# A change to a kernel

A Trainium2 kernel in raw Bass. Each change is traced through the code before it is run; then its result is given, and at the end why.

## The inputs

From the reference program:

~~~python
kernel_name = 'mk_gnn_ffn_d1_gnn_r8_880d69'
~~~

The reference program's inputs, by name, type and shape:

~~~text
x: float32 [1250, 512]
src: int32 [20000]
dst: int32 [20000]
L0_gnn_W1: float32 [512, 512]
L0_gnn_b1: float32 [512]
L0_gnn_W2: float32 [512, 512]
L0_gnn_b2: float32 [512]
L0_ffn_router_w: float32 [8, 512]
L0_ffn_router_b: float32 [8]
L0_ffn_fc1_w: float32 [8, 2048, 512]
L0_ffn_fc1_b: float32 [8, 2048]
L0_ffn_fc2_w: float32 [8, 512, 1024]
L0_ffn_fc2_b: float32 [8, 512]
~~~

## The kernel

This version passes the check below. Parts that the changes do not touch are left out, as marked.

~~~python
from contextlib import ExitStack
import concourse.bass as bass
from concourse import mybir
# ... lines 4 to 9 stand in the diff
ACT = mybir.ActivationFunctionType
AX = mybir.AxisListType
P = 128
N = 1250
D = 512
EDGES = 20000
# ... lines 16 to 23 stand in the diff
HID = 1024
CH = 6
ACT_CHUNKS = (1, 3, 2, 4, 5)
CW = KD * D
MAXT = (TOP * N + (P - 1) * EX + EX) // P
MINT = -(-TOP * N // P)
EPS = 1e-5
NO_NODE = 4095
def build(nc, x, src, dst, W1, b1, W2, b2, rw, rb, wall, fc1b, fc2b, out):
    rows_dram = nc.dram_tensor("expert_rows", (( MAXT + 1) * P, D), F32).ap()
    y_dram = nc.dram_tensor("expert_out", ((MAXT + 1) * P, D), F32).ap()
    with ExitStack() as ctx:
        def sb(name, shape, dt, c=ctx):
            return c.enter_context(nc.sbuf_tensor(name, shape, dt))
        def sem(name):
            return ctx.enter_context(nc.semaphore(name))
# ... lines 40 to 52 stand in the diff
def graph_block(nc, outer, env):
    x, src, dst, W1, b1, W2, b2, rw, rb, wall, fc2b = (env[k] for k in (
        "x", "src", "dst", "W1", "b1", "W2", "b2", "rw", "rb", "wall", "fc2b"))
    ident, xres, raw, wts, slots, yslots, gstart, ps = (env[k] for k in (
        "ident", "xres", "raw", "wts", "slots", "yslots", "gstart", "ps"))
    raw_in, scattered, rows_dram, y_dram = env["raw_in"], env["scattered"], env["rows_dram"], env["y_dram"]
    with ExitStack() as ctx:
        def sb(name, shape, dt):
# ... lines 61 to 86 stand in the diff
        stat = sb("stat", [P, 6], F32)
        mv = sb("mv", [P, NT, 2], F32)
        sd = sb("sd", [P, NT], F32)
        rs = sb("rs", [P, NT], F32)
        deg = sb("deg", [P, NT], F32)
        dis = sb("dis", [P, NT], F32)
        t4 = sb("t4", [P, 4, NT], F32)
        ones_b = sb("ones_b", [P, P], BF16)
# ... lines 95 to 100 left out
        top = sb("top", [P, TOP, NT, EX], F32)
        mx = sb("mx", [P, 6, NT], F32)
        mem_b = sb("mem_b", [P, NT, EX], BF16)
        rank = sb("rank", [P, NT, EX], F32)
        e8 = sb("e8", [P, 6, EX], F32)
# ... lines 106 to 113 stand in the diff
        w2_in = sem("w2_in")
        consts_in = sem("consts_in")
        fc2b_in = sem("fc2b_in")
        zero_out = sem("zero_out")
        pool_made = sem("pool_made")
        flags_made = sem("flags_made")
        flags_summed = sem("flags_summed")
        ranges_made = sem("ranges_made")
        dve = sem("dve")
        var_made = sem("var_made")
        root_made = sem("root_made")
        xn_made = sem("xn_made")
        xnT_ps = sem("xnT_ps")
# ... lines 127 to 142 stand in the diff
        agg2_ps = sem("agg2_ps")
        agg2_out = sem("agg2_out")
        lg_ps = sem("lg_ps")
        mem_made = sem("mem_made")
        rank_ps = sem("rank_ps")
# ... lines 148 to 152 left out
        GROUPS = [(0, 512), (512, 1024), (1024, NP)]
        bank = lambda i: ps[:, i, :]
        flat = ps[:, :, :].rearrange("p b n -> p (b n)")
        block = ctx.enter_context(nc.Block())
        @block.sync
        def _(sp):
            sp.dma_start(dst_i[:, :], dst).then_inc(edges_in, 16)
            sp.dma_start(src_i[:, :], src).then_inc(edges_in, 16)
            xt = x[0:(NT - 1) * P, :].rearrange("(t p) d -> p t d", p=P)
            for i in range(3):
                sp.dma_start(xres[:, 3 * i:3 * i + 3, :], xt[:, 3 * i:3 * i + 3, :]).then_inc(x_in[i], 16)
            sp.dma_start(Wg[:, :, :], W1.rearrange("(k p) n -> p k n", p=P)).then_inc(w1_in, 16)
            sp.wait_ge(pool_made, 1)
            sp.dma_start(xres[0:TAIL, NT - 1, :], x[(NT - 1) * P:N, :]).then_inc(x_in[3], 16)
            sp.dma_start(b1c[:, :], b1).then_inc(consts_in, 16)
# ... lines 168 to 175 stand in the diff
                sp.dma_start(rows_dram[g * P:(g + 1) * P, :], zeros).then_inc(zero_out, 16)
            for g in range(MINT + 1, MAXT + 1):
# ... lines 178 to 185 stand in the diff
            def step(ins):
                nonlocal made
                made += 1
                ins.then_inc(pool_made, 1)
                pool.wait_ge(pool_made, made)
            step(pool.memset(xres[:, NT - 1, :], 0.0))
            step(pool.memset(eyez[:, :], 0.0))
            mid = eyez[:, NP - P:NP]
            step(pool.affine_select(out=mid, in_=mid, compare_op=ALU.not_equal, fill=1.0, base=0,
                                    pattern=[[-1, P]], channel_multiplier=1))
            step(pool.memset(ident[:, :], 0.0))
# ... lines 197 to 208 stand in the diff
                                    base=0, pattern=[[1, P]], channel_multiplier=-1))
            step(pool.memset(valid[:, :], 1.0))
            step(pool.affine_select(out=valid[:, :], in_=valid[:, :], compare_op=ALU.is_gt, fill=0.0,
                                    base=N, pattern=[[-P, NT]], channel_multiplier=-1))
            step(pool.iota(iota_e[:, :, :], pattern=[[0, NT], [1, EX]], base=-EX, channel_multiplier=0,
# ... lines 214 to 219 stand in the diff
                n = P if t < NT - 1 else TAIL
                for k in range(TOP):
                    pool.indirect_dma_start(
                        rows_dram, bass.IndirectOffsetOnAxis(slots[0:n, k, t:t + 1], 0),
                        xn1[0:n, t, :], None).then_inc(scattered, 16)
            pool.wait_ge(scattered, 16 * NT * TOP)
        @block.tensor
        def _(pe):
            pe.wait_ge(flags_made, 1)
            pe.wait_ge(pool_made, 6)
            for a in range(0, NT * ET, 512):
# ... lines 231 to 236 stand in the diff
                return tr
            for t in range(NT + 1):
                if t < NT:
                    pe.wait_ge(xn_made, t + 1)
                    if t >= 2:
                        pe.wait_ge(xnT_made, t - 1)
                    transposes(t, xn[:, t % 2, :], bank(6 + t % 2)).then_inc(xnT_ps, 1)
                if t >= 1:
# ... lines 245 to 247 left out
                    pe.wait_ge(xnT_made, s + 1)
                    if s >= 2:
                        pe.wait_ge(h_made, s - 1)
                    for k in range(KD):
                        mm = pe.matmul(bank(4 + s % 2), xnT[:, s % 2, k, :], Wg[:, k, :],
                                       start=(k == 0), stop=(k == KD - 1))
                    mm.then_inc(h_ps, 1)
# ... lines 255 to 262 stand in the diff
                    n = 3 * b + q
                    if n >= 2:
                        pe.wait_ge(ct_made, n - 1)
                    for k in range(4 * q, min(4 * q + 4, NT)):
                        tr = pe.transpose(bank(6 + n % 2)[:, (k % 4) * P:(k % 4 + 1) * P],
                                          Cs[:, k * P:(k + 1) * P], ident[:, :])
                    tr.then_inc(ct_ps, 1)
            for b in range(NT):
                o = flat[:, 1536 * (b % 2):1536 * (b % 2) + NP + 1]
                if b == 1:
                    pe.wait_ge(h_made, NT)
                if b >= 2:
                    pe.wait_ge(counts_out, b - 1)
                at = NP - P - b * P
# ... lines 277 to 345 stand in the diff
            for s in range(1, NT):
                mm = pe.matmul(bank(2)[:, s * EX:NT * EX], ones_b[:, :], mem[:, 0:(NT - s) * EX],
                               start=False, stop=(s == NT - 1), skip_group_check=True)
            for t in range(NT):
                mm = pe.matmul(bank(5)[:, 0:EX], ones_b[:, :], mem_b[:, t, :], start=(t == 0),
                               stop=(t == NT - 1))
            mm.then_inc(rank_ps, 1)
            pe.wait_ge(fc2b_in, 16)
            for t in range(NT):
# ... lines 355 to 359 left out
                if t >= 2:
                    pe.wait_ge(agg2_out, NT + t - 1)
                pe.matmul(bank(3 + t % 2), cwT[:, t, :], fc2b_sb, start=True, stop=True).then_inc(eb_ps, 1)
        @block.scalar
        def _(act):
# ... lines 365 to 368 left out
            for t in range(NT + 1):
# ... lines 370 to 372 left out
                if t < NT:
                    act.wait_ge(xnT_ps, t + 1)
                    if t >= 2:
                        act.wait_ge(h_ps, t - 1)
                    act.activation(xnT[:, t % 2, :, :].rearrange("p k n -> p (k n)"), bank(6 + t % 2),
                                   ACT.Copy).then_inc(xnT_made, 1)
                if t >= 1:
                    act.wait_ge(h_ps, t)
                    act.activation(h[:, t - 1, :], bank(4 + (t - 1) % 2), ACT.Copy).then_inc(h_made, 1)
            def ct_block(b):
                for q in range(3):
# ... lines 384 to 389 stand in the diff
            for b in range(NT):
                act.wait_ge(counts_ps, b + 1)
                if b >= 1:
                    ct_needed = 3 * b
                    act.wait_ge(ct_ps, ct_needed)
                act.activation(deg[:, b:b + 1], flat[:, 1536 * (b % 2) + NP:1536 * (b % 2) + NP + 1], ACT.Copy)
                act.activation(Cs[:, :], flat[:, 1536 * (b % 2):1536 * (b % 2) + NP], ACT.Copy)\
# ... lines 397 to 402 stand in the diff
            n = 0
            for lo, hi in GROUPS:
                for j in range(KD):
                    act.wait_ge(agg1_scaled, n + 1)
                    act.activation(h1T[:, j, lo:hi], h1T[:, j, lo:hi], ACT.Relu, bias=b1c[:, j:j + 1])\
                       .then_inc(h1T_made, 1)
                    n += 1
# ... lines 410 to 417 stand in the diff
                if m >= 2:
                    act.wait_ge(lg_ps, m - 1)
                act.activation(xnT[:, m % 2, :, :].rearrange("p k n -> p (k n)"), bank(6 + m % 2),
                               ACT.Copy).then_inc(xnT_made, 1)
            act.wait_ge(var_made, 6 + NT)
            act.activation(mx[:, 3, :], mx[:, 2, :], ACT.Exp).then_inc(root_made, 1)
            for t in range(NT):
                act.wait_ge(cwT_ps, t + 1)
                act.activation(cwT[:, t, :], bank(6 + t % 2)[0:EX, 0:P], ACT.Copy).then_inc(cwT_made, 1)
        @block.vector
        def _(v):
            done = 0
            def link(ins):
                nonlocal done
                done += 1
# ... lines 433 to 443 stand in the diff
                link(v.tensor_tensor(a, y, y, ALU.mult))
                link(v.tensor_tensor(b, a, var, ALU.mult))
                link(v.tensor_scalar(a, b, -0.5, 1.5, ALU.mult, ALU.add))
                link(v.tensor_tensor(y, y, a, ALU.mult))
            def stats(t):
                link(v.bn_stats(stat[:, :], xres[:, t, :]))
                link(v.bn_aggr(mv[:, t, :], stat[:, :]))
            for g in range(4):
                a, b = 3 * g, min(3 * g + 3, NT)
                v.wait_ge(x_in[g], 16)
                if g == 3:
                    v.wait_ge(pool_made, 1)
                for t in range(a, b):
                    stats(t)
                v.tensor_scalar(mv[:, a:b, 1], mv[:, a:b, 1], EPS, None, ALU.add).then_inc(var_made, 1)
                v.wait_ge(root_made, g + 1)
                rsqrt(rs[:, a:b], sd[:, a:b], mv[:, a:b, 1], t4[:, 0, a:b], t4[:, 1, a:b])
                for t in range(a, b):
                    if t >= 2:
# ... lines 463 to 517 stand in the diff
                    v.wait_ge(agg1_ps, n + 1)
# ... lines 519 to 524 stand in the diff
            link(f)
            v.wait_ge(h_ps, 2 * NT)
            for m in range(NT):
                v.wait_ge(agg2_ps, m + 1)
                f = v.scalar_tensor_tensor(xres[:, m, :], bank(3 + m % 2), dis[:, m:m + 1], xres[:, m, :],
                                           ALU.mult, ALU.add)
                f.then_inc(agg2_out, 1)
                v.wait_ge(agg2_out, m + 1)
                stats(m)
                v.tensor_scalar(mv[:, m, 1:2], mv[:, m, 1:2], EPS, None, ALU.add).then_inc(var_made, 1)
                v.wait_ge(var_made, 6 + m)
                v.wait_ge(root_made, 6 + m)
                rsqrt(rs[:, m:m + 1], sd[:, m:m + 1], mv[:, m, 1:2], t4[:, 0, m:m + 1], t4[:, 1, m:m + 1])
# ... lines 538 to 544 stand in the diff
            for k in range(TOP):
                link(v.tensor_reduce(mx[:, k, :], lg[:, :, :], AX.X, ALU.max))
                link(v.tensor_tensor(sc8[:, 0, :, :], lg[:, :, :], bc(mx[:, k, :]), ALU.is_equal))
                link(v.tensor_tensor(sc8[:, 1, :, :], sc8[:, 0, :, :], iota_e[:, :, :], ALU.mult))
                link(v.tensor_reduce(mx[:, 4, :], sc8[:, 1, :, :], AX.X, ALU.min))
                link(v.tensor_tensor(top[:, k, :, :], iota_e[:, :, :], bc(mx[:, 4, :]), ALU.is_equal))
                if k == 0:
                    link(v.scalar_tensor_tensor(lg[:, :, :], top[:, 0, :, :], -3.0e38, lg[:, :, :],
                                                ALU.mult, ALU.add))
            v.tensor_tensor(mx[:, 2, :], mx[:, 1, :], mx[:, 0, :], ALU.subtract).then_inc(var_made, 1)
            link(v.tensor_tensor(sc8[:, 0, :, :], top[:, 0, :, :], top[:, 1, :, :], ALU.add))
            v.tensor_tensor(mem_b[:, :, :], sc8[:, 0, :, :], bc(valid[:, :]), ALU.mult).then_inc(mem_made, 1)
            v.wait_ge(var_made, 6 + NT)
            v.wait_ge(root_made, 6 + NT)
            link(v.tensor_scalar(mx[:, 4, :], mx[:, 3, :], 1.0, None, ALU.add))
            link(v.reciprocal(wts[:, 0, :], mx[:, 4, :]))
            link(v.tensor_tensor(wts[:, 1, :], wts[:, 0, :], mx[:, 3, :], ALU.mult))
# ... lines 562 to 577 left out
            for k in range(TOP):
                link(v.tensor_tensor(sc8[:, 0, :, :], top[:, k, :, :], rank[:, :, :], ALU.mult))
                link(v.tensor_reduce(mx[:, 4, :], sc8[:, 0, :, :], AX.X, ALU.add))
                link(v.tensor_scalar(slots[:, k, :], mx[:, 4, :], 0.0, None, ALU.add))
                link(v.tensor_scalar(yslots[:, k, :], mx[:, 4, :], float(P), None, ALU.add))
            v.sem_inc(slots_made, 1)
            link(v.tensor_tensor(sc8[:, 0, :, :], top[:, 0, :, :], bc(wts[:, 0, :]), ALU.mult))
            link(v.tensor_tensor(sc8[:, 1, :, :], top[:, 1, :, :], bc(wts[:, 1, :]), ALU.mult))
            v.tensor_tensor(sc8[:, 0, :, :], sc8[:, 0, :, :], sc8[:, 1, :, :], ALU.add).then_inc(cw_made, 1)
            for t in range(NT):
                v.wait_ge(eb_ps, t + 1)
                v.tensor_tensor(xres[:, t, :], xres[:, t, :], bank(3 + t % 2), ALU.add).then_inc(agg2_out, 1)
def expert_block(nc, outer, env):
    wall, fc1b, out = env["wall"], env["fc1b"], env["out"]
    ident, xres, raw, wts, yslots, gstart, ps = (env[k] for k in (
        "ident", "xres", "raw", "wts", "yslots", "gstart", "ps"))
    raw_in, rows_dram, y_dram = env["raw_in"], env["rows_dram"], env["y_dram"]
    with ExitStack() as ctx:
        def sb(name, shape, dt):
# ... lines 597 to 602 stand in the diff
        xg = sb("xg", [P, D], F32)
        xhi = sb("xhi", [P, KD, P], F32R)
        xlo = sb("xlo", [P, KD, P], F32R)
        t1 = sb("t1", [P, 2, D], F32)
        sl = sb("sl", [P, 2, D], F32)
        a = sb("a", [P, 2, D], F32)
        ahi = sb("ahi", [P, 2, KD, P], F32R)
        alo = sb("alo", [P, 2, KD, P], F32R)
        ysb = sb("ysb", [P, D], F32)
# ... lines 612 to 637 left out
        bank = lambda i: ps[:, i, :]
# ... lines 639 to 643 left out
        def hi_ready(eng, e, c):
            if c == 0:
                eng.wait_ge(hi_dve, e + 1)
            else:
                eng.wait_ge(hi_act, (CH - 1) * e + ACT_CHUNKS.index(c) + 1)
# ... lines 649 to 653 left out
        def tiles(eng, e):
            first = eng.value_load(gstart[0:1, bass.ds(e, 1)], min_val=0, max_val=MAXT - 1)
            last = eng.value_load(gstart[0:1, bass.ds(e + 1, 1)], min_val=1, max_val=MAXT)
# ... lines 657 to 659 left out
        def _(sp):
# ... lines 661 to 665 left out
            with sp.Fori(0, EX - 1) as e:
                for c in range(CH):
                    hi_ready(sp, e, c)
                    sp.sem_inc(tick, 1)
                    lo_ready(sp, e, c)
                    sp.sem_inc(tick, 1)
                    sp.dma_start(raw[:, c, :], wall[bass.ds(e * CH + CH + c, 1), :, :]
                                 .rearrange("a p n -> (a p) n")).then_inc(raw_in[c], 16)
                sp.wait_ge(bias_free, e + 1)
                load_bias(e + 1)
            for t in range(NT):
                n = P if t < NT - 1 else TAIL
                sp.wait_ge(summed, TOP * (t + 1))
                sp.dma_start(out[t * P:t * P + n, :], xres[0:n, t, :]).then_inc(out_stored, 16)
            sp.wait_ge(out_stored, 16 * NT)
        @block.gpsimd
        def _(pool):
# ... lines 683 to 689 left out
            pool.sem_inc(tick, 1)
            for t in range(NT):
                n = P if t < NT - 1 else TAIL
                for k in range(TOP):
                    pool.indirect_dma_start(
                        yg[0:n, t, k, :], None, y_dram,
                        bass.IndirectOffsetOnAxis(yslots[0:n, k, t:t + 1], 0)).then_inc(got[t], 16)
        @block.tensor
        def _(pe):
            def transposes(to, of):
                for k in range(KD):
                    tr = pe.transpose(to[:, k * P:(k + 1) * P], of[:, k * P:(k + 1) * P], ident[:, :])
                return tr
# ... lines 703 to 705 left out
            pe.sem_inc(fc1_ps, 1)
            def product(o, hi, lo, c, e=None, part=(0, 3 * KD), start=True, stop=True):
                steps = [(k, l, w) for l, w in ((hi, whi), (lo, whi), (hi, wlo)) for k in range(KD)]
                for n in range(*part):
# ... lines 710 to 714 left out
                    mm = pe.matmul(o, l[:, k, :], w[:, c, k, :], start=start and n == 0,
                                   stop=stop and n == len(steps) - 1)
                return mm
            with pe.Fori(0, EX) as e:
                first, last = tiles(pe, e)
                with pe.Fori(first, last) as g:
# ... lines 721 to 726 left out
                    product(bank(0), xhi, xlo, 0, e, (KD, 3 * KD)).then_inc(fc1_ps, 1)
# ... lines 728 to 731 left out
                    product(bank(3), xhi, xlo, 3, e, (KD, 3 * KD)).then_inc(fc1_ps, 1)
# ... lines 733 to 746 left out
        def _(act):
# ... lines 748 to 750 left out
            def store_y(g):
                act.wait_ge(y_ps, g + 1)
                act.activation(ysb[:, :], bank(Y), ACT.Copy).then_inc(y_out, 1)
# ... lines 754 to 763 left out
            with act.Fori(0, EX) as e:
                for c in ACT_CHUNKS:
                    if c == 4:
                        first, last = tiles(act, e)
                        act.wait_ge(y_ps, first + 1)
                    act.wait_ge(raw_in[c], 16 * e + 16)
                    act.activation(chunk(whi, c), raw[:, c, :], ACT.Copy).then_inc(hi_act, 1)
                with act.Fori(first, last) as g:
# ... lines 772 to 782 left out
                    act.sem_inc(tick, 1)
# ... lines 784 to 786 left out
            act.sem_inc(tick, 1)
        @block.vector
        def _(v):
            def lower_x(n):
                v.wait_ge(xhi_made, n)
                v.tensor_tensor(xlo[:, :, :].rearrange("p k n -> p (k n)"), bank(XT),
                                xhi[:, :, :].rearrange("p k n -> p (k n)"), ALU.subtract).then_inc(xlo_made, 1)
            lower_x(1)
            with v.Fori(0, EX) as e:
                v.wait_ge(raw_in[0], 16 * e + 16)
                v.tensor_copy(chunk(whi, 0), raw[:, 0, :]).then_inc(hi_dve, 1)
                for c in range(3):
# ... lines 799 to 801 left out
                    v.tensor_tensor(chunk(wlo, c), raw[:, c, :], chunk(whi, c), ALU.subtract).then_inc(lo_dve, 1)
                first, last = tiles(v, e)
                with v.Fori(first, last) as g:
                    def gate(q):
                        v.wait_ge(fc1_ps, 4 * g + 2 * q + 2)
                        v.tensor_tensor(t1[:, q, :], bank(2 * q), bias[:, q, 0, :], ALU.add).then_inc(t1_made, 1)
                    def up(q):
# ... lines 809 to 813 left out
                        v.tensor_tensor(a[:, q, :], a[:, q, :], sl[:, q, :], ALU.mult).then_inc(a_made, 1)
# ... lines 815 to 826 left out
                v.sem_inc(bias_free, 1)
# ... lines 828 to 868 left out
~~~

## The check

Each version is built for the chip and then run in the instruction-level simulator with its race detector on. The run must end, and the outputs must be finite and agree with the reference within bounds. A version can fail by a data race, a semaphore race, a deadlock, NaN or inf, wrong values, a read of memory that it has not written, or a refusal by the build. The simulator fills memory that was never written with NaN and refuses most reads of bytes that still belong to an earlier tile.

## Change 1, to the kernel above

~~~diff
--- before.py
+++ after.py
@@ -4,6 +4,7 @@
 F32 = mybir.dt.float32
 F32R = mybir.dt.float32r
 BF16 = mybir.dt.bfloat16
+FP8 = mybir.dt.float8e4
 FP16 = mybir.dt.float16
 I32 = mybir.dt.int32
 ALU = mybir.AluOpType
@@ -16,8 +17,9 @@
 NT = -(-N // P)
 NP = NT * P
 TAIL = N - (NT - 1) * P
-ET = 2 * -(-EDGES // (2 * P))
-EP = ET // 2
+EG = 4
+GE = -(-EDGES // (EG * P))
+ET = EG * GE
 KD = D // P
 EX = 8
 TOP = 2
@@ -40,13 +42,13 @@
         ps = ctx.enter_context(nc.psum_tensor("ps", [P, 8, 512], F32))
         ident = sb("ident", [P, P], F32)
         xres = sb("xres", [P, NT, D], F32)
-        raw = sb("raw", [P, CH, CW], F32)
         wts = sb("wts", [P, TOP, NT], F32)
         slots = sb("slots", [P, TOP, NT], I32)
         yslots = sb("yslots", [P, TOP, NT], I32)
         gstart = sb("gstart", [1, EX + 1], I32)
+        with nc.sbuf_tensor("raw", [P, CH, CW], F32) as raw:
+            pass
         raw_in = [sem(f"raw_in{c}") for c in range(CH)]
-        router_done = sem("router_done")
         scattered = sem("scattered")
         graph_block(nc, ctx, locals())
         expert_block(nc, ctx, locals())
@@ -61,26 +63,41 @@
             return ctx.enter_context(nc.sbuf_tensor(name, shape, dt))
         def sem(name):
             return ctx.enter_context(nc.semaphore(name))
-        CT = sb("CT", [P, NT, NP], F32)
+        with (nc.sbuf_tensor("hot_d", [P, ET, P], BF16) as hot_d,
+              nc.sbuf_tensor("flags", [P, NT * ET], BF16) as flags):
+            pass
+        with (nc.sbuf_tensor("hhi", [P, NT, D], F32R) as hhi,
+              nc.sbuf_tensor("hlo", [P, NT, D], F32R) as hlo,
+              nc.sbuf_tensor("dis_bc", [P, NP], F32) as dis_bc):
+            pass
+        sb("raw_place", [P, CH, CW], F32)
+        Cs = sb("Cs", [P, NP], F32)
+        with nc.sbuf_tensor("CTx", [P, NT, NP], F32) as CTx:
+            pass
+        CT = sb("CT", [P, NT, NP], F32R)
+        CTlo = sb("CTlo", [P, NT, NP], FP8)
         h = sb("h", [P, NT, D], F32)
+        with (nc.sbuf_tensor("hot_s", [P, EG, NP], BF16) as hot_s,
+              nc.sbuf_tensor("eyez", [P, 2 * NP], BF16) as eyez,
+              nc.sbuf_tensor("iota", [P, NP], FP16) as iota,
+              nc.sbuf_tensor("src_i", [P, ET], I32) as src_i,
+              nc.sbuf_tensor("dst_i", [P, ET], I32) as dst_i):
+            pass
+        with nc.sbuf_tensor("ranges_row", [1, 2 * NP], F32) as spare:
+            pass
         h1T = sb("h1T", [P, KD, NP], F32)
         xn1 = h1T[:, :, :].rearrange("p a b -> p (a b)").rearrange("p (t d) -> p t d", t=NT)
-        flags = h1T[:, :, :].rearrange("p a b -> p (a b)")[:, 0:NT * ET // 2].bitcast(BF16)
-        spare = h1T[:, :, :].rearrange("p a b -> p (a b)")[:, NT * ET // 2:]
         Wg = sb("Wg", [P, KD, D], F32)
-        Cs = sb("Cs", [P, NP], F32)
-        hot_s = sb("hot_s", [P, 2, NP + 4], BF16)
-        hot_d = sb("hot_d", [P, 2, P], BF16)
-        eyez = sb("eyez", [P, 2 * NP], BF16)
-        iota = sb("iota", [P, NP], FP16)
         xn = sb("xn", [P, 2, D], F32)
         xnT = sb("xnT", [P, 2, KD, P], F32)
-        dis_bc = sb("dis_bc", [P, NP], F32)
         b2_bc = sb("b2_bc", [P, D], F32)
-        src_i = sb("src_i", [P, ET], I32)
-        dst_i = sb("dst_i", [P, ET], I32)
         src_f = sb("src_f", [P, ET], F32)
-        dst_f = sb("dst_f", [P, ET], F32)
+        dst_f = sb("dst_f", [P, ET], FP16)
+        blk_f = sb("blk_f", [P, ET], F32)
+        src_m = sb("src_m", [P, ET], F32)
+        many = sb("many", [P, 1], F32)
+        many_b = sb("many_b", [P, 1], BF16)
+        many_i = sb("many_i", [1, 1], I32)
         b1c = sb("b1c", [P, KD], F32)
         rwT = sb("rwT", [P, KD, EX], F32)
         rb_bc = sb("rb_bc", [P, EX], F32)
@@ -106,8 +123,9 @@
         thr = sb("thr", [P, EX, NT], F32)
         cmp8 = sb("cmp8", [P, EX, NT], F32)
         rng_i = sb("rng_i", [1, 2, NT], I32)
-        cwT = Cs[0:EX, :].rearrange("p (t n) -> p t n", t=NT)
-        fc2b_sb = dis_bc[0:EX, 0:D]
+        h_flat = h[:, :, :].rearrange("p t d -> p (t d)")
+        cwT = h_flat[0:EX, 0:NP].rearrange("p (t n) -> p t n", t=NT)
+        fc2b_sb = h_flat[0:EX, NP:NP + D]
         edges_in = sem("edges_in")
         x_in = [sem(f"x_in{i}") for i in range(4)]
         w1_in = sem("w1_in")
@@ -127,16 +145,24 @@
         xnT_made = sem("xnT_made")
         h_ps = sem("h_ps")
         h_made = sem("h_made")
+        hot_d_made = sem("hot_d_made")
         hot_made = sem("hot_made")
         hot_free = sem("hot_free")
         counts_ps = sem("counts_ps")
         counts_out = sem("counts_out")
         ct_ps = sem("ct_ps")
         ct_made = sem("ct_made")
+        ct_copied = sem("ct_copied")
+        ctlo_made = sem("ctlo_made")
+        whole_made = sem("whole_made")
         diag_made = sem("diag_made")
         disbc_ps = sem("disbc_ps")
         disbc_made = sem("disbc_made")
-        h_scaled = sem("h_scaled")
+        dis_made = sem("dis_made")
+        many_summed = sem("many_summed")
+        many_found = sem("many_found")
+        hhi_made = sem("hhi_made")
+        hlo_made = sem("hlo_made")
         agg1_ps = sem("agg1_ps")
         agg1_scaled = sem("agg1_scaled")
         h1T_made = sem("h1T_made")
@@ -168,8 +194,6 @@
             sp.dma_start(rwT[:, :, :], rw.rearrange("(k p) e -> p k e", p=P)).then_inc(consts_in, 16)
             sp.dma_start(rb_bc[:, :], rb.partition_broadcast(P)).then_inc(consts_in, 16)
             sp.dma_start(b2_bc[:, :], b2.partition_broadcast(P)).then_inc(consts_in, 16)
-            for c in range(CH):
-                sp.dma_start(raw[:, c, :], wall[c, :, :]).then_inc(raw_in[c], 16)
             sp.wait_ge(pool_made, 3)
             zeros = eyez[:, 0:2 * D].bitcast(F32)
             for g in range(MAXT + 1):
@@ -178,8 +202,12 @@
                 sp.dma_start(y_dram[g * P:(g + 1) * P, :], zeros).then_inc(zero_out, 16)
             sp.wait_ge(h_ps, NT)
             sp.dma_start(Wg[:, :, :], W2.rearrange("(k p) n -> p k n", p=P)).then_inc(w2_in, 16)
-            sp.wait_ge(agg1_scaled, 3 * KD)
+            sp.wait_ge(hhi_made, NT)
+            sp.wait_ge(hlo_made, NT)
             sp.dma_start(fc2b_sb, fc2b).then_inc(fc2b_in, 16)
+            sp.wait_ge(agg2_ps, NT)
+            for c in range(CH):
+                sp.dma_start(raw[:, c, :], wall[c, :, :]).then_inc(raw_in[c], 16)
         @block.gpsimd
         def _(pool):
             made = 0
@@ -197,12 +225,11 @@
             step(pool.affine_select(out=ident[:, :], in_=ident[:, :], compare_op=ALU.not_equal, fill=1.0,
                                     base=0, pattern=[[-1, P]], channel_multiplier=1))
             step(pool.memset(ones_b[:, :], 1.0))
-            step(pool.iota(iota[:, :], pattern=[[1, NP]], base=0, channel_multiplier=0,
+            step(pool.iota(iota[:, :], pattern=[[1, NP]], base=1, channel_multiplier=0,
                            allow_small_or_imprecise_dtypes=True))
-            step(pool.memset(hot_s[:, :, :], 1.0))
-            step(pool.iota(spare[0:1, 0:ET], pattern=[[1, EP], [0, 2]], base=1, channel_multiplier=0,
+            step(pool.iota(spare[0:1, 0:GE], pattern=[[1, GE]], base=1, channel_multiplier=0,
                            allow_small_or_imprecise_dtypes=True))
-            step(pool.iota(spare[0:1, ET:2 * ET], pattern=[[-1, EP], [0, 2]], base=EP, channel_multiplier=0,
+            step(pool.iota(spare[0:1, GE:2 * GE], pattern=[[-1, GE]], base=GE, channel_multiplier=0,
                            allow_small_or_imprecise_dtypes=True))
             step(pool.memset(ones_f[:, :], 1.0))
             step(pool.affine_select(out=below[:, :], in_=ones_b[:, :], compare_op=ALU.is_gt, fill=0.0,
@@ -214,6 +241,15 @@
                            allow_small_or_imprecise_dtypes=True))
             step(pool.iota(thr[:, :, :], pattern=[[0, EX], [P, NT]], base=0, channel_multiplier=0,
                            allow_small_or_imprecise_dtypes=True))
+            for n in range(3 * NT):
+                b, q = n // 3, n % 3
+                m = min(4, NT - 4 * q)
+                pool.wait_ge(ct_copied, n + 1)
+                pool.wait_ge(ct_made, n + 1)
+                pool.tensor_tensor(CTlo[:, 4 * q:4 * q + m, b * P:(b + 1) * P],
+                                   xn[:, n % 2, 0:m * P].rearrange("p (k n) -> p k n", k=m),
+                                   CT[:, 4 * q:4 * q + m, b * P:(b + 1) * P], ALU.subtract, saturate=False)\
+                    .then_inc(ctlo_made, 1)
             pool.wait_ge(zero_out, 16 * (2 * MAXT + 1 - MINT))
             pool.wait_ge(slots_made, 1)
             for t in range(NT):
@@ -231,6 +267,12 @@
                 b = min(a + 512, NT * ET)
                 mm = pe.matmul(flat[0:1, a:b], ones_b[:, 0:1], flags[:, a:b], start=True, stop=True)
             mm.then_inc(flags_summed, 1)
+            def either(large, products):
+                with pe.If(large != 0):
+                    pe.wait_ge(whole_made, NT)
+                    products(CTx, lambda part: part.bitcast(F32))
+                with pe.Else():
+                    products(CT, lambda part: part)
             def transposes(t, of, to):
                 for k in range(KD):
                     tr = pe.transpose(to[:, k * P:(k + 1) * P], of[:, k * P:(k + 1) * P], ident[:, :])
@@ -255,8 +297,8 @@
             n_hot = pe.alloc_register("pe_hot")
             pe.reg_mov(n_hot, 0)
             pe.wait_ge(ranges_made, 1)
-            pe.wait_ge(pool_made, 8)
-            pe.sem_inc(hot_free, 2)
+            pe.wait_ge(hot_d_made, 1)
+            pe.sem_inc(hot_free, EG)
             def ct_block(b):
                 pe.wait_ge(counts_out, b + 1)
                 for q in range(3):
@@ -277,69 +319,86 @@
                 for lo, hi in ((0, 512), (512, 1024), (1024, NP + 1)):
                     pe.matmul(o[:, lo:hi], eyez[:, NP - P:NP], eyez[:, at + lo:at + hi],
                               start=True, stop=False, skip_group_check=True)
-                first = pe.value_load(rng_i[0:1, 0, b:b + 1], min_val=0, max_val=EP - 1)
-                last = pe.value_load(rng_i[0:1, 1, b:b + 1], min_val=1, max_val=EP)
-                with pe.Fori(first, last):
-                    for j in range(2):
+                first = pe.value_load(rng_i[0:1, 0, b:b + 1], min_val=0, max_val=GE - 1)
+                last = pe.value_load(rng_i[0:1, 1, b:b + 1], min_val=1, max_val=GE)
+                with pe.Fori(first, last) as i:
+                    for j in range(EG):
                         pe.reg_add(n_hot, n_hot, 1)
                         pe.wait_ge(hot_made, n_hot)
-                        for lo, hi in ((0, 512), (512, 1024), (1024, NP + 1)):
-                            mm = pe.matmul(o[:, lo:hi], hot_d[:, j, :], hot_s[:, j, lo:hi],
-                                           start=False, stop=False, skip_group_check=True)
-                        mm.then_inc(hot_free, 1)
+                        to_tile = hot_d[:, bass.ds(EG * i + j, 1), :].rearrange("p a n -> p (a n)")
+                        source = hot_s[:, j, :]
+                        for lo, hi in GROUPS:
+                            pe.matmul(o[:, lo:hi], to_tile, source[:, lo:hi],
+                                      start=False, stop=False, skip_group_check=True)
+                        pe.matmul(o[:, NP:NP + 1], to_tile, flags[:, bass.ds(EG * i + (b * ET + j), 1)],
+                                  start=False, stop=False, skip_group_check=True).then_inc(hot_free, 1)
                 pe.matmul(o[:, 0:1], eyez[:, NP - P:NP], eyez[:, 0:1], start=False, stop=True,
                           skip_group_check=True).then_inc(counts_ps, 1)
                 if b >= 1:
                     ct_block(b - 1)
             ct_block(NT - 1)
-            pe.wait_ge(pool_made, 11)
+            pe.wait_ge(dis_made, 1)
+            pe.matmul(bank(5)[0:1, 0:1], many_b[:, :], ones_b[:, 0:1], start=True, stop=True)\
+              .then_inc(many_summed, 1)
+            pe.wait_ge(pool_made, 10)
             for t in range(NT):
                 pe.wait_ge(diag_made, t + 1)
                 mm = pe.matmul(flat[:, t * P:(t + 1) * P], ones_f[:, :], xn[:, t % 2, 0:P],
                                start=(t % 4 == 0), stop=True, skip_group_check=True)
                 mm.then_inc(disbc_ps, 1)
-            n = 0
-            pe.wait_ge(h_scaled, NT)
             pe.wait_ge(ct_made, 3 * NT)
-            for lo, hi in GROUPS:
-                for j in range(KD):
-                    if n >= 2:
-                        pe.wait_ge(agg1_scaled, n - 1)
-                    for k in range(NT):
-                        mm = pe.matmul(bank(3 + n % 2)[:, 0:hi - lo], h[:, k, j * P:(j + 1) * P],
-                                       CT[:, k, lo:hi], start=(k == 0), stop=(k == NT - 1))
-                    mm.then_inc(agg1_ps, 1)
-                    n += 1
+            pe.wait_ge(many_found, 1)
+            large = pe.value_load(many_i[0:1, 0:1], min_val=0, max_val=1)
+            def aggregate1(counts, view):
+                n = 0
+                for lo, hi in GROUPS:
+                    for j in range(KD):
+                        if n >= 2:
+                            pe.wait_ge(agg1_scaled, n - 1)
+                        for i in range(2 * NT):
+                            k, part = i % NT, (hhi, hlo)[i // NT]
+                            if n == 0:
+                                pe.wait_ge((hhi_made, hlo_made)[i // NT], k + 1)
+                            mm = pe.matmul(bank(3 + n % 2)[:, 0:hi - lo], view(part[:, k, j * P:(j + 1) * P]),
+                                           counts[:, k, lo:hi], start=(i == 0), stop=(i == 2 * NT - 1))
+                        mm.then_inc(agg1_ps, 1)
+                        n += 1
+            either(large, aggregate1)
             pe.wait_ge(w2_in, 16)
             for m in range(NT):
                 pe.wait_ge(h1T_made, KD * (m // 4 + 1))
                 if m >= 2:
-                    pe.wait_ge(h_made, NT + m - 1)
+                    pe.wait_ge(hhi_made, NT + m - 1)
+                    pe.wait_ge(hlo_made, NT + m - 1)
                 for k in range(KD):
                     mm = pe.matmul(bank(5 + m % 2), h1T[:, k, m * P:(m + 1) * P], Wg[:, k, :],
                                    start=(k == 0), stop=(k == KD - 1))
                 mm.then_inc(h_ps, 1)
-            pe.wait_ge(h_made, 2 * NT)
             pe.wait_ge(disbc_made, 1)
-            for m in range(NT + 3):
-                if m < NT:
+            def aggregate2(counts, view):
+                for m in range(NT + 2):
+                    if m < NT:
+                        if m >= 2:
+                            pe.wait_ge(agg2_out, m - 1)
+                        for i in range(2 * NT):
+                            k, part = i % NT, (hhi, hlo)[i // NT]
+                            if m == 0:
+                                pe.wait_ge((hhi_made, hlo_made)[i // NT], NT + k + 1)
+                            mm = pe.matmul(bank(3 + m % 2), counts[:, k, m * P:(m + 1) * P],
+                                           view(part[:, k, :]), start=(i == 0), stop=(i == 2 * NT - 1))
+                        mm.then_inc(agg2_ps, 1)
+                    if 1 <= m <= NT:
+                        s = m - 1
+                        pe.wait_ge(xn_made, NT + s + 1)
+                        transposes(s, xn1[:, s, :], bank(6 + s % 2)).then_inc(xnT_ps, 1)
                     if m >= 2:
-                        pe.wait_ge(agg2_out, m - 1)
-                    for k in range(NT):
-                        mm = pe.matmul(bank(3 + m % 2), CT[:, k, m * P:(m + 1) * P], h[:, k, :],
-                                       start=(k == 0), stop=(k == NT - 1))
-                    mm.then_inc(agg2_ps, 1)
-                if 1 <= m <= NT:
-                    s = m - 1
-                    pe.wait_ge(xn_made, NT + s + 1)
-                    transposes(s, xn1[:, s, :], bank(6 + s % 2)).then_inc(xnT_ps, 1)
-                if 2 <= m <= NT + 1:
-                    s = m - 2
-                    pe.wait_ge(xnT_made, NT + s + 1)
-                    for k in range(KD):
-                        mm = pe.matmul(bank(1)[:, s * EX:(s + 1) * EX], xnT[:, s % 2, k, :], rwT[:, k, :],
-                                       start=(k == 0 and s == 0), stop=(k == KD - 1), skip_group_check=True)
-                    mm.then_inc(lg_ps, 1)
+                        s = m - 2
+                        pe.wait_ge(xnT_made, NT + s + 1)
+                        for k in range(KD):
+                            mm = pe.matmul(bank(1)[:, s * EX:(s + 1) * EX], xnT[:, s % 2, k, :], rwT[:, k, :],
+                                           start=(k == 0 and s == 0), stop=(k == KD - 1), skip_group_check=True)
+                        mm.then_inc(lg_ps, 1)
+            either(large, aggregate2)
             pe.wait_ge(mem_made, 1)
             mem = mem_b[:, :, :].rearrange("p t e -> p (t e)")
             pe.matmul(bank(2)[:, 0:NT * EX], below[:, :], mem, start=True, stop=False, skip_group_check=True)
@@ -384,6 +443,10 @@
                     n = 3 * b + q
                     m = min(4, NT - 4 * q)
                     act.wait_ge(ct_ps, n + 1)
+                    if n >= 2:
+                        act.wait_ge(ctlo_made, n - 1)
+                    act.activation(xn[:, n % 2, 0:m * P], bank(6 + n % 2)[:, 0:m * P], ACT.Copy)\
+                       .then_inc(ct_copied, 1)
                     act.activation(CT[:, 4 * q:4 * q + m, b * P:(b + 1) * P],
                                    bank(6 + n % 2)[:, 0:m * P].rearrange("p (k n) -> p k n", k=m),
                                    ACT.Copy).then_inc(ct_made, 1)
@@ -397,6 +460,9 @@
                    .then_inc(counts_out, 1)
                 ct_block(b)
             root(5, sd[:, :], t4[:, 3, :])
+            act.wait_ge(dis_made, 1)
+            for t in range(NT):
+                act.activation(hhi[:, t, :], h[:, t, :], ACT.Copy, scale=dis[:, t:t + 1]).then_inc(hhi_made, 1)
             act.wait_ge(disbc_ps, NT)
             act.activation(dis_bc[:, :], flat[:, 0:NP], ACT.Copy).then_inc(disbc_made, 1)
             act.wait_ge(consts_in, 64)
@@ -410,8 +476,9 @@
             for m in range(NT):
                 act.wait_ge(h_ps, NT + m + 1)
                 if m == 0:
-                    act.wait_ge(agg1_ps, 12)
-                act.activation(h[:, m, :], bank(5 + m % 2), ACT.Copy, scale=dis[:, m:m + 1]).then_inc(h_made, 1)
+                    act.wait_ge(agg1_ps, 3 * KD)
+                act.activation(hhi[:, m, :], bank(5 + m % 2), ACT.Copy, scale=dis[:, m:m + 1])\
+                   .then_inc(hhi_made, 1)
             for m in range(NT):
                 root(6 + m, sd[:, m:m + 1], mv[:, m, 1:2])
                 act.wait_ge(xnT_ps, NT + m + 1)
@@ -433,11 +500,13 @@
                 ins.then_inc(dve, 1)
                 v.wait_ge(dve, done)
             v.wait_ge(edges_in, 32)
-            link(v.tensor_scalar(src_f[:, :], src_i[:, :], 0.0, None, ALU.add))
-            link(v.tensor_scalar(dst_f[:, :], dst_i[:, :], 0.0, None, ALU.add))
-            link(v.tensor_scalar(dst_i[:, :], dst_i[:, :], 7, None, ALU.arith_shift_right))
+            link(v.tensor_scalar(src_f[:, :], src_i[:, :], 1.0, None, ALU.add))
+            link(v.tensor_scalar(src_i[:, :], dst_i[:, :], P - 1, None, ALU.bitwise_and))
+            v.tensor_scalar(dst_f[:, :], src_i[:, :], 1.0, None, ALU.add)
+            link(v.tensor_scalar(dst_i[:, :], dst_i[:, :], P.bit_length() - 1, None, ALU.arith_shift_right))
+            link(v.tensor_scalar(blk_f[:, :], dst_i[:, :], 0.0, None, ALU.add))
             for b in range(NT):
-                f = v.tensor_scalar(flags[:, b * ET:(b + 1) * ET], dst_i[:, :], float(b), None, ALU.is_equal)
+                f = v.tensor_scalar(flags[:, b * ET:(b + 1) * ET], blk_f[:, :], float(b), None, ALU.is_equal)
             f.then_inc(flags_made, 1)
             def rsqrt(y, s, var, a, b):
                 link(v.reciprocal(y, s))
@@ -463,55 +532,74 @@
                         v.wait_ge(xnT_ps, t - 1)
                     v.tensor_scalar(xn[:, t % 2, :], xres[:, t, :], mv[:, t, 0:1], rs[:, t:t + 1],
                                     ALU.subtract, ALU.mult).then_inc(xn_made, 1)
-                if g == 0:
-                    v.wait_ge(flags_summed, 1)
-                    v.wait_ge(pool_made, 10)
-                    r = spare[0:1, 2 * ET:2 * ET + NT * ET]
-                    r3 = r.rearrange("p (b t) -> p b t", b=NT)
-                    link(v.tensor_scalar(r, flat[0:1, 0:NT * ET], 1.0, None, ALU.min))
-                    r2 = spare[0:1, 2 * ET + NT * ET:2 * ET + 2 * NT * ET]
-                    r23 = r2.rearrange("p (b t) -> p b t", b=NT)
-                    lim = spare[0:1, 2 * ET + 2 * NT * ET:2 * ET + 2 * NT * ET + 4 * NT]
-                    up = spare[0:1, 0:ET].unsqueeze(1).to_broadcast([1, NT, ET])
-                    down = spare[0:1, ET:2 * ET].unsqueeze(1).to_broadcast([1, NT, ET])
-                    link(v.tensor_tensor(r23, r3, up, ALU.mult))
-                    link(v.tensor_reduce(lim[:, 0:NT], r23, AX.X, ALU.max))
-                    link(v.tensor_tensor(r23, r3, down, ALU.mult))
-                    link(v.tensor_reduce(lim[:, NT:2 * NT], r23, AX.X, ALU.max))
-                    link(v.tensor_scalar(lim[:, 0:NT], lim[:, 0:NT], 1.0, None, ALU.max))
-                    link(v.tensor_scalar(lim[:, NT:2 * NT], lim[:, NT:2 * NT], -1.0, float(EP), ALU.mult, ALU.add))
-                    link(v.tensor_scalar(lim[:, 2 * NT:3 * NT], lim[:, 0:NT], -1.0, None, ALU.add))
-                    link(v.tensor_tensor(rng_i[0:1, 0, :], lim[:, NT:2 * NT], lim[:, 2 * NT:3 * NT], ALU.min))
-                    v.tensor_scalar(rng_i[0:1, 1, :], lim[:, 0:NT], 0.0, None, ALU.add).then_inc(ranges_made, 1)
-                    v.wait_ge(ranges_made, 1)
-            v.wait_ge(pool_made, 8)
+            v.wait_ge(flags_summed, 1)
+            v.wait_ge(pool_made, 9)
+            at = 2 * GE
+            row = spare[0:1, at:at + NT * GE]
+            row2 = spare[0:1, at + NT * GE:at + 2 * NT * GE]
+            lim = spare[0:1, at + 2 * NT * GE:at + 2 * NT * GE + 3 * NT].rearrange("p (q b) -> p q b", b=NT)
+            by_tile = lambda a: a.rearrange("p (b i) -> p b i", b=NT)
+            weight = lambda q: spare[0:1, q * GE:(q + 1) * GE].unsqueeze(1).to_broadcast([1, NT, GE])
+            link(v.tensor_reduce(row, flat[0:1, 0:NT * ET].rearrange("p (a j) -> p a j", j=EG), AX.X, ALU.max))
+            link(v.tensor_scalar(row, row, 1.0, None, ALU.min))
+            for q in range(2):
+                link(v.tensor_tensor(by_tile(row2), by_tile(row), weight(q), ALU.mult))
+                link(v.tensor_reduce(lim[:, q, :], by_tile(row2), AX.X, ALU.max))
+            link(v.tensor_scalar(lim[:, 0, :], lim[:, 0, :], 1.0, None, ALU.max))
+            link(v.tensor_scalar(lim[:, 1, :], lim[:, 1, :], -1.0, float(GE), ALU.mult, ALU.add))
+            link(v.tensor_scalar(lim[:, 2, :], lim[:, 0, :], -1.0, None, ALU.add))
+            link(v.tensor_tensor(lim[:, 1, :], lim[:, 1, :], lim[:, 2, :], ALU.min))
+            v.tensor_scalar(rng_i[0:1, 0, :], lim[:, 1, :], 0.0, None, ALU.add)
+            v.tensor_scalar(rng_i[0:1, 1, :], lim[:, 0, :], 0.0, None, ALU.add).then_inc(ranges_made, 1)
+            v.wait_ge(ranges_made, 1)
+            v.tensor_tensor(hot_d[:, :, :], iota[:, 0:P].unsqueeze(1).to_broadcast([P, ET, P]),
+                            dst_f[:, :].unsqueeze(2).to_broadcast([P, ET, P]), ALU.is_equal)\
+             .then_inc(hot_d_made, 1)
             n_hot = v.alloc_register("v_hot")
             v.reg_mov(n_hot, 0)
             for b in range(NT):
-                first = v.value_load(rng_i[0:1, 0, b:b + 1], min_val=0, max_val=EP - 1)
-                last = v.value_load(rng_i[0:1, 1, b:b + 1], min_val=1, max_val=EP)
+                if b >= 1:
+                    v.wait_ge(hot_made, n_hot)
+                link(v.scalar_tensor_tensor(src_m[:, :], blk_f[:, :], float(b), src_f[:, :],
+                                            ALU.is_equal, ALU.mult))
+                first = v.value_load(rng_i[0:1, 0, b:b + 1], min_val=0, max_val=GE - 1)
+                last = v.value_load(rng_i[0:1, 1, b:b + 1], min_val=1, max_val=GE)
                 with v.Fori(first, last) as i:
-                    for j in range(2):
+                    for j in range(EG):
                         v.reg_add(n_hot, n_hot, 1)
                         v.wait_ge(hot_free, n_hot)
-                        v.tensor_scalar(hot_s[:, j, 0:NP], iota[:, :], src_f[:, bass.ds(2 * i + j, 1)], None,
-                                        ALU.is_equal)
-                        v.tensor_scalar(hot_d[:, j, :], iota[:, b * P:(b + 1) * P],
-                                        dst_f[:, bass.ds(2 * i + j, 1)], None, ALU.is_equal).then_inc(hot_made, 1)
+                        v.tensor_scalar(hot_s[:, j, :], iota[:, :],
+                                        src_m[:, bass.ds(EG * i + j, 1)], None, ALU.is_equal)\
+                         .then_inc(hot_made, 1)
             v.wait_ge(counts_out, NT)
             v.tensor_scalar(t4[:, 3, :], deg[:, :], 1.0, None, ALU.add).then_inc(var_made, 1)
             v.wait_ge(var_made, 5)
             v.wait_ge(root_made, 5)
             rsqrt(dis[:, :], sd[:, :], t4[:, 3, :], t4[:, 0, :], t4[:, 1, :])
+            link(v.tensor_reduce(many[:, :], deg[:, :], AX.X, ALU.max))
+            v.tensor_scalar(many_b[:, :], many[:, :], 4000.0, None, ALU.is_gt).then_inc(dis_made, 1)
+            v.wait_ge(ctlo_made, 3 * NT)
             for t in range(NT):
                 if t >= 2:
                     v.wait_ge(disbc_ps, t - 1)
                 v.tensor_scalar(xn[:, t % 2, 0:P], ident[:, :], dis[:, t:t + 1], None, ALU.mult)\
                  .then_inc(diag_made, 1)
+            v.wait_ge(many_summed, 1)
+            v.tensor_scalar(many_i[0:1, :], bank(5)[0:1, 0:1], 1.0, None, ALU.min).then_inc(many_found, 1)
+            v.wait_ge(many_found, 1)
+            large = v.value_load(many_i[0:1, 0:1], min_val=0, max_val=1)
+            with v.If(large != 0):
+                for k in range(NT):
+                    v.tensor_tensor(CTx[:, k, :], CT[:, k, :], CTlo[:, k, :], ALU.add).then_inc(whole_made, 1)
+            with v.Else():
+                v.sem_inc(whole_made, NT)
             v.wait_ge(h_made, NT)
             for t in range(NT):
-                v.tensor_scalar(h[:, t, :], h[:, t, :], dis[:, t:t + 1], None, ALU.mult).then_inc(h_scaled, 1)
+                v.wait_ge(hhi_made, t + 1)
+                v.scalar_tensor_tensor(hlo[:, t, :], h[:, t, :], dis[:, t:t + 1], hhi[:, t, :],
+                                       ALU.mult, ALU.subtract).then_inc(hlo_made, 1)
             v.wait_ge(disbc_made, 1)
+            v.wait_ge(zero_out, 16 * (2 * MAXT + 1 - MINT))
             n = 0
             for lo, hi in GROUPS:
                 for j in range(KD):
@@ -519,6 +607,11 @@
                     v.tensor_tensor(h1T[:, j, lo:hi], bank(3 + n % 2)[:, 0:hi - lo], dis_bc[:, lo:hi], ALU.mult)\
                      .then_inc(agg1_scaled, 1)
                     n += 1
+            for m in range(NT):
+                v.wait_ge(h_ps, NT + m + 1)
+                v.wait_ge(hhi_made, NT + m + 1)
+                v.scalar_tensor_tensor(hlo[:, m, :], bank(5 + m % 2), dis[:, m:m + 1], hhi[:, m, :],
+                                       ALU.mult, ALU.subtract).then_inc(hlo_made, 1)
             v.wait_ge(consts_in, 64)
             for t in range(NT):
                 f = v.tensor_tensor(xres[:, t, :], xres[:, t, :], b2_bc[:, :], ALU.add)
@@ -538,7 +631,7 @@
                 v.tensor_scalar(xn1[:, m, :], xres[:, m, :], mv[:, m, 0:1], rs[:, m:m + 1],
                                 ALU.subtract, ALU.mult).then_inc(xn_made, 1)
             v.wait_ge(lg_ps, NT)
-            v.wait_ge(pool_made, 16)
+            v.wait_ge(pool_made, 15)
             bc = lambda a: a.unsqueeze(2).to_broadcast([P, NT, EX])
             link(v.tensor_tensor(lg[:, :, :], bank(1)[:, 0:NT * EX].rearrange("p (t e) -> p t e", t=NT),
                                  rb_bc[:, :].unsqueeze(1).to_broadcast([P, NT, EX]), ALU.add))
@@ -597,6 +690,7 @@
             return ctx.enter_context(nc.sbuf_tensor(name, shape, dt))
         def sem(name):
             return ctx.enter_context(nc.semaphore(name))
+        sb("raw_place2", [P, CH, CW], F32)
         whi = sb("whi", [P, CH, KD, D], F32R)
         wlo = sb("wlo", [P, CH, KD, D], F32R)
         bias = sb("bias", [P, 2, 2, D], F32)
~~~

### Trace

1. Hunks in order.
 - Constants: `ET` becomes 4·40 = 160 (was 158).
 - `raw` is opened and closed, so its address is reused. `router_done` goes.
 - `hot_d`, `flags`, `hhi`, `hlo`, `dis_bc` are laid over `raw`; `raw_place` holds the space. `CTx` lies over `CT`. `hot_s`, `eyez`, `iota`, `src_i`, `dst_i` and `spare` lie under `h1T`.
 - `cwT` and `fc2b_sb` move into `h`. New semaphores appear.
 - sp: the `raw` loads move behind `agg2_ps`, the fc2b load behind `hhi_made` and `hlo_made`.
 - Pool: one step fewer, plus a `CTlo` loop.
 - PE: `either`, groups of four edge columns, `many`, F32R aggregations.
 - ACT: `ct_copied`, `hhi`.
 - DVE: edge preparation, ranges, `hot_d`, `src_m`, `many`, `CTx`, `hlo`.
 - Expert block: `raw_place2`.

2. Layout. `raw` is 6·2048·4 = 49152 bytes. `hot_d` takes 160·128·2 = 40960 and `flags` 3200, together 44160. `hhi` and `hlo` take 20480 each and `dis_bc` 5120, together 46080. Both fit. Under `h1T` (20480): 10240 + 5120 + 2560 + 640 + 640 = 19200. `spare` is 10240 bytes over `hot_s` alone; its highest index is 80 + 800 + 30 = 910 of 2560. `CTx` and `CT` are both 51200 at one base.

3. Space. Old large tensors besides `raw`, `CT`, `h`, `h1T`, `Wg`, `xn`, `xnT`, `b2_bc`, `Cs`: hot_s 5136, hot_d 512, eyez 5120, iota 2560, dis_bc 5120, four edge arrays 2528, about 20976. New: CTlo 12800, src_f/blk_f/src_m 1920, dst_f 320, under 100 for `many`, about 15140. The graph phase shrinks, and the expert phase keeps `raw` under another name.

4. Pool step numbers. xres 1, eyez 2–3, ident 4–5, ones_b 6, iota 7, spare 8 and 9, ones_f 10, below 11, valid 12–13, iota_e 14, thr 15. The waits read 1, 3, 6, 9, 10 and 15. `hot_d` needs iota (7) and sits behind `v.wait_ge(pool_made, 9)`. The matmul on `ones_f` waits for 10. All match.

5. Edge values. Does padding 4095 leak? 4095>>7 = 31 equals no block 0..9, so its flag and `src_m` are 0, and iota starts at 1, so its `hot_s` column is zero. A real edge in block b gives src+1 against iota 1..1280, and dst&127, plus 1, against 1..128; FP16 holds these exactly. The degree column now comes from `flags[:, bass.ds(EG * i + (b * ET + j), 1)]`, so the removed ones column is not missed. The dst_f instruction has no link, but the Trainium skill gives the VectorE queue as strict FIFO, and the following `link` on the same engine covers it.

6. Ranges. One flagged group i = 5: last = 6, first = 40 − 35 = 5. No flags: last = 1, first = min(40, 0) = 0. Both are legal. The block now runs after all statistics; PE needs `ranges_made` only after its transposes and h products, and no DVE wait in the statistics loop needs ranges. `hot_s` overwrites `spare` only after DVE's own `ranges_made` wait.

7. The hot loop. `sem_inc(hot_free, EG)` gives 4. Trip 1 writes slots 0..3 with n_hot 1..4; n_hot = 5 needs hot_free 5, which is the release of slot 0. `src_m` is rewritten for b = 1 after `v.wait_ge(hot_made, n_hot)` and finished by `link`. PE and DVE load the same bounds, so the counts agree at the last trip too.

8. The ct copies. n = 0 and 1 write the two halves of `xn`; n = 2 waits ctlo_made ≥ 1, which frees half 0; n = 29 waits 28. Pool waits for both ct semaphores at n+1. PE overwrites bank 6 or 7 after `ct_made` n−1, which follows both ACT reads. Pool has no wait pending on ACT before this loop, and inside it ACT at n waits only for Pool's item n−2, so no cycle forms. Pool touches only SBUF. DVE rewrites `xn` for the diagonal after ctlo_made 30.

9. Does `hhi` overwrite `hot_d` or `flags` early? The last PE read precedes the last `counts_ps`, then ACT `counts_out` 10, DVE `dis_made`, ACT's wait. Ordered. `hlo` and `dis_bc` come later on the same chain.

10. Bank 5. Block 9 used banks 3–5 and its degree column is in bank 5; `dis_made` lies behind ACT's reading. DVE reads the `many` result, and PE waits `many_found` before any further use of bank 5. The degrees, likely all under 4000, give large = 0, so the F32R branch runs; the `CTx` branch is not taken. `whole_made` is waited for only there.

11. First aggregation. PE waits `hhi_made` and `hlo_made` per k at n = 0. Each group has 20 products with one start. `h1T` lies over `eyez`, which zeroing DMAs read: `v.wait_ge(zero_out, 16 * (2 * MAXT + 1 - MINT))` stands before the first `h1T` write. PE's eyez and hot_s reads ended before `counts_out`.

12. Second h. ACT waits agg1_ps 12 before overwriting `hhi`; DVE has waited agg1_ps 12 in its loop before `hlo`. For m, ACT reads bank 5+m%2, then DVE behind hhi_made NT+m+1, while ACT may take the other bank. PE at m = 2 waits both at 11, so bank 5 is free. The Trainium skill makes two engines on one bank and quadrant an error; these waits keep them apart.

13. Second aggregation: m = 0 waits counts to 20, and banks 3 and 4 were drained through h1T_made 12. Bank 6 and 7 transposes follow `hhi_made` and `hlo_made` 20. The loop ends at m = 11, logits s = 9, ten `lg_ps`.

14. Moved DMAs. fc2b enters `h` after hhi_made 10 and hlo_made 10, so both readers of `h` are done. `raw` enters after agg2_ps 10, so hhi and hlo have been read; `dis_bc` was read before h1T_made 12, on which PE waited. Expert conversions wait `raw_in`.

15. Operands. F32R meets F32R in each product, and the other branch bitcasts both sides to F32. Counts are small integers, so CT is exact, and hhi plus hlo carries the value. `saturate=False`, `If` and register-indexed weights are builder matters on which the Trainium skill does not say.

16. Forecast: a pass. The riskiest access is the `raw` load over hhi, hlo and dis_bc, closed by `sp.wait_ge(agg2_ps, NT)`; the residual doubt is the builder's view of reused names and F32R.

Verdict before the run: it passes the check (chance of passing: 79 in 100).

### Result

The version passed the check.

## Why change 1 passed

A near version read memory that it had not written, or went out of bounds:

~~~text
RuntimeError: Attempt to read data for sbuf tensor CTr (id: 21) accessed memory that's potentially conflicting with
  - CT (line 74, 
~~~

From that version to this one (the hunks that bear on the fault; 3 others are left out):

~~~diff
--- before.py
+++ after.py
@@ -72,7 +73,8 @@
         sb("raw_place", [P, CH, CW], F32)
         Cs = sb("Cs", [P, NP], F32)
-        with nc.sbuf_tensor("CT", [P, NT, NP], F32) as CT:
+        with nc.sbuf_tensor("CTx", [P, NT, NP], F32) as CTx:
             pass
-        CTr = sb("CTr", [P, NT, NP], F32R)
+        CT = sb("CT", [P, NT, NP], F32R)
+        CTlo = sb("CTlo", [P, NT, NP], FP8)
         h = sb("h", [P, NT, D], F32)
         with (nc.sbuf_tensor("hot_s", [P, EG, NP], BF16) as hot_s,
@@ -237,4 +242,13 @@
             step(pool.iota(thr[:, :, :], pattern=[[0, EX], [P, NT]], base=0, channel_multiplier=0,
                            allow_small_or_imprecise_dtypes=True))
+            for n in range(3 * NT):
+                b, q = n // 3, n % 3
+                m = min(4, NT - 4 * q)
+                pool.wait_ge(ct_copied, n + 1)
+                pool.wait_ge(ct_made, n + 1)
+                pool.tensor_tensor(CTlo[:, 4 * q:4 * q + m, b * P:(b + 1) * P],
+                                   xn[:, n % 2, 0:m * P].rearrange("p (k n) -> p k n", k=m),
+                                   CT[:, 4 * q:4 * q + m, b * P:(b + 1) * P], ALU.subtract, saturate=False)\
+                    .then_inc(ctlo_made, 1)
             pool.wait_ge(zero_out, 16 * (2 * MAXT + 1 - MINT))
             pool.wait_ge(slots_made, 1)
@@ -256,7 +270,8 @@
             def either(large, products):
                 with pe.If(large != 0):
-                    products(CT, lambda part: part.bitcast(F32))
+                    pe.wait_ge(whole_made, NT)
+                    products(CTx, lambda part: part.bitcast(F32))
                 with pe.Else():
-                    products(CTr, lambda part: part)
+                    products(CT, lambda part: part)
             def transposes(t, of, to):
                 for k in range(KD):
@@ -429,4 +444,8 @@
                     m = min(4, NT - 4 * q)
                     act.wait_ge(ct_ps, n + 1)
+                    if n >= 2:
+                        act.wait_ge(ctlo_made, n - 1)
+                    act.activation(xn[:, n % 2, 0:m * P], bank(6 + n % 2)[:, 0:m * P], ACT.Copy)\
+                       .then_inc(ct_copied, 1)
                     act.activation(CT[:, 4 * q:4 * q + m, b * P:(b + 1) * P],
                                    bank(6 + n % 2)[:, 0:m * P].rearrange("p (k n) -> p k n", k=m),
@@ -567,4 +587,11 @@
             v.wait_ge(many_summed, 1)
             v.tensor_scalar(many_i[0:1, :], bank(5)[0:1, 0:1], 1.0, None, ALU.min).then_inc(many_found, 1)
+            v.wait_ge(many_found, 1)
+            large = v.value_load(many_i[0:1, 0:1], min_val=0, max_val=1)
+            with v.If(large != 0):
+                for k in range(NT):
+                    v.tensor_tensor(CTx[:, k, :], CT[:, k, :], CTlo[:, k, :], ALU.add).then_inc(whole_made, 1)
+            with v.Else():
+                v.sem_inc(whole_made, NT)
             v.wait_ge(h_made, NT)
             for t in range(NT):
~~~

The easiest place to break was the count matrix. PE wants it as `F32R` and, in the `large` branch, as `F32`, in one range of bytes.

The near version had `CT` as `F32`, closed it and put `CTr` at the same base. ACT's `act.activation(CT[...], ...)` wrote the bytes as `CT`, and `products(CTr, lambda part: part)` read them as `CTr`. The message says a read of `CTr` "accessed memory that's potentially conflicting with" `CT`. It names no instruction; the reader is likely a matmul of that branch. The rule, from the message and the check's text: for most reads, bytes have to be read under the tensor that last wrote them.

Now `CT = sb("CT", [P, NT, NP], F32R)` is the name ACT writes, Pool reads and `products(CT, lambda part: part)` reads, after `pe.wait_ge(ct_made, 3 * NT)`. The overlay `CTx` has a writer of its own: DVE adds `CT` and `CTlo` into `CTx[:, k, :]`, and PE waits `whole_made` NT before reading it. `CTlo` keeps what the `F32R` copy loses, so the sum restores the count. DVE's `v.wait_ge(ctlo_made, 3 * NT)` stands before that rewrite. Whether a run took the `large` branch is not shown: not run, as far as printed.

On a chip. No chip run of this version is shown, and a pass in the simulator leaves that open.

The trace in hindsight. The forecast was right. Steps 9, 11 and 14 closed most of the real risks, those over reused bytes, by naming writer, reader and wait. For the count matrix the trace gave the shared base (step 2), the waits of the ct copies (step 8) and the `whole_made` wait (step 10); it never followed who writes `CT` and `CTx` under those names, and step 16 ranked the `raw` load as riskiest.

One clause of step 15 is false: the other branch does not bitcast both sides. Only the `hhi` and `hlo` parts go through `part.bitcast(F32)`; `CTx` is declared `F32` and is used as it stands. 

Step 10 guesses the degrees, and step 5 takes it that the padding is `NO_NODE`, which no printed line shows. The result settles step 15's doubts: the build accepts `saturate=False`, `If` and the register-indexed weights. It also settles step 16's doubt about reused names and `F32R`.

To carry over. When a change lays a second tensor name and dtype over the same bytes, check for each name that, before any branch reads it, the last instruction to write those bytes writes them under that name, with a wait or an explicit drain between.
